# A change to a kernel

A Trainium2 kernel in raw Bass. Each change is traced through the code before it is run; then its result is given, and at the end why.

## The inputs

From the reference program:

~~~python
kernel_name = 'mk_decoder_postln_d1_seqx_r8_197fe4'
~~~

The reference program's inputs, by name, type and shape:

~~~text
x: float32 [16, 56, 256]
ctx_1024: float32 [16, 1500, 128]
L0_attn_Wq: float32 [16, 256, 16]
L0_attn_bq: float32 [16, 16]
L0_attn_Wk: float32 [16, 256, 16]
L0_attn_bk: float32 [16, 16]
L0_attn_Wv: float32 [16, 256, 16]
L0_attn_bv: float32 [16, 16]
L0_attn_Wo: float32 [256, 256]
L0_attn_bo: float32 [256]
L0_xattn_Wq: float32 [256, 2048]
L0_xattn_Wk: float32 [128, 2048]
L0_xattn_Wv: float32 [128, 2048]
L0_xattn_Wo: float32 [2048, 256]
L0_xattn_gq: float32 [128]
L0_xattn_gk: float32 [128]
L0_ffn_proj1: float32 [1024, 256]
L0_ffn_proj1_bias: float32 [1024]
L0_ffn_proj2: float32 [256, 1024]
L0_ffn_proj2_bias: float32 [256]
L0_ffn_gate_w: float32 [256, 8]
~~~

## The kernel

This version passes the check below. Parts that the changes do not touch are left out, as marked.

~~~python
import concourse.bass as bass
from concourse import mybir
from contextlib import ExitStack
F32 = mybir.dt.float32
F32R = mybir.dt.float32r
ALU = mybir.AluOpType
ACT = mybir.ActivationFunctionType
AX = mybir.AxisListType
B, T, E = 16, 56, 256
C, SK = 128, 1500
NH, HD = 16, 16
XH, XD = 16, 128
FF = 1024
P = 128
TOK = B * T
NT = TOK // P
EC = E // P
KT = 12
KP = SK // KT
UH = 8
UW = UH * T
# ... lines 22 to 25 left out
def overlay(nc, name, shape, dt=F32):
    with nc.sbuf_tensor(name, shape, dt) as t:
        return t
def rsqrt_refine(dve, link, y, a, t, gain=1.0):
    link(dve.tensor_tensor(t, y, y, ALU.mult))
    link(dve.tensor_tensor(t, t, a, ALU.mult))
    link(dve.tensor_scalar(t, t, -0.5, 1.5, ALU.mult, ALU.add))
# ... lines 33 to 40 left out
def self_attention(nc, a, ident, gains, x_nat, xT, x1T_hi, x1T_lo, qo, wk_parts, xq_lo, vo_stored):
    ctx = ExitStack()
    with ctx:
        def sb(name, shape, dt=F32):
            return ctx.enter_context(nc.sbuf_tensor(name, shape, dt))
        def sem(name):
            return ctx.enter_context(nc.semaphore(name))
# ... lines 48 to 64 left out
        stat = sb("sa_stat", [P, NT, 6])
        mv = sb("sa_mv", [P, NT, 2])
        rmax = sb("sa_rmax", [P, NP, NH])
        rsum = sb("sa_rsum", [P, 2, NH])
        lna = sb("sa_lna", [P, NT])
        lnl = sb("sa_lnl", [P, NT])
        lny = sb("sa_lny", [P, NT])
        lnt = sb("sa_lnt", [P, NT])
        ps = ctx.enter_context(nc.psum_tensor("sa_ps", [P, 8, 512], F32))
        scratch = qo[:, :, :].rearrange("p h t -> p (h t)")
        xwvT = scratch[:, 0:XH * C].rearrange("p (h c) -> p h c", h=XH)
        xwo = scratch[:, XH * C:XH * (C + E)].rearrange("p (h e) -> p h e", h=XH)
        vo = scratch[:, XH * (C + E):XH * (C + 2 * E)]
        xwq = scratch[:, XH * (C + 2 * E):XH * (C + 2 * E) + EC * XH * XD]
        xq_hi = wk_parts[:, :, :].rearrange("p s n -> p (s n)")
        WQ_PART = EC * XH * XD // PAIRS
# ... lines 81 to 101 left out
        GROUPS = (0, 4), (4, NT)
        block = ctx.enter_context(nc.Block())
        @block.sync
        def _(sp):
# ... lines 106 to 114 left out
            sp.dma_start(xwvT, a.xv_wT.rearrange("(h d) c -> d h c", d=XD)).then_inc(xvo_loaded, 16)
            sp.dma_start(xwo, a.xo_w.rearrange("(h d) e -> d h e", d=XD)).then_inc(xvo_loaded, 16)
            sp.wait_ge(kT_mm, 4)
            sp.dma_start(wo[:, :, :], a.sa_wo.rearrange("(k p) n -> p k n", p=P)).then_inc(o_loaded, 16)
            sp.wait_ge(vo_ready, XH // 4)
            half = XH * E // 2
            sp.dma_start(a.vo.rearrange("p h e -> p (h e)")[:, 0:half], vo[:, 0:half]).then_inc(vo_stored, 16)
            sp.wait_ge(vo_ready, XH // 2)
            sp.dma_start(a.vo.rearrange("p h e -> p (h e)")[:, half:], vo[:, half:]).then_inc(vo_stored, 16)
        @block.gpsimd
        def _(pool):
# ... lines 126 to 128 left out
            def shift(p):
                pr = probs[:, p % NP, :, 0:T]
                pool.wait_ge(max_ready, p + 1)
                pool.tensor_tensor(pr, pr, rmax[:, p % NP, :].unsqueeze(2).broadcast_to([P, NH, T]),
                                   ALU.subtract).then_inc(shifted, 1)
# ... lines 134 to 138 left out
            for p in range(3):
                shift(p)
            norm(0)
            for p in range(PAIRS):
                if p + 1 < PAIRS:
                    norm(p + 1)
                if p + 3 < PAIRS:
                    shift(p + 3)
                if p == 5:
                    pool.wait_ge(x_loaded, 32)
                if p >= 5:
                    for n in ((0, 1, 2), (3, 4), (5, 6))[p - 5]:
                        pool.tensor_tensor(x_nat[:, n, :], x_nat[:, n, :], bo[:, :], ALU.add).then_inc(xb_ready, 1)
        @block.scalar
        def _(act):
# ... lines 154 to 165 left out
            def take_v(m):
# ... lines 167 to 169 left out
                act.activation(vbd[0:T, 4 * m:4 * m + 4, :, 0:HD],
                               ps[0:T, m, :].rearrange("p (b g d) -> p b g d", b=4, d=HD),
                               ACT.Copy).then_inc(v_low, 1)
# ... lines 173 to 176 left out
            def take_pT(p):
# ... lines 178 to 180 left out
                act.activation(pT[:, p % 2, :, :], ps[:, 0:2, :].rearrange("p k (g q) -> p (k g) q", q=P),
                               ACT.Copy).then_inc(pT_ready, 1)
# ... lines 183 to 187 left out
            def take_vo(m):
                act.wait_ge(vo_mm, m + 1)
                act.activation(vo[:, m * 2 * E:(m + 1) * 2 * E], ps[:, 6 + m % 2, :], ACT.Copy).then_inc(vo_ready, 1)
            def table(g):
                tiles = slice(*GROUPS[g])
# ... lines 193 to 196 left out
            def x1T_high(n):
                act.wait_ge(x1T_mm, n + 1)
                act.activation(x1T_hi[:, :, n * P:(n + 1) * P],
                               ps[:, n % 2, 0:EC * P].rearrange("p (k t) -> p k t", k=EC),
                               ACT.Copy).then_inc(hi_ready, 1)
# ... lines 202 to 206 left out
            for p in range(PAIRS):
# ... lines 208 to 212 left out
                part = slice(p * WQ_PART, (p + 1) * WQ_PART)
                act.activation(xq_hi[:, part], xwq[:, part], ACT.Copy).then_inc(xq_hi_ready, 1)
# ... lines 215 to 229 left out
        def _(dve):
# ... lines 231 to 233 left out
            for m in range(4):
                i, n = divmod(m, 2)
                dve.wait_ge(kT_mm, m + 1)
                for par in range(2):
                    dve.tensor_scalar(kT2[:, i, par, n * UW:(n + 1) * UW], ps[:, 4 + m, 0:UW],
                                      bias[:, 1, i:i + 1], parity[:, par:par + 1],
                                      ALU.add, ALU.mult).then_inc(kT_ready, 1)
# ... lines 241 to 245 left out
            def head_rows(p):
# ... lines 247 to 251 left out
                for i in range(EC):
                    for o in range(2):
                        col = 2 * T * i + T * o
                        dve.scalar_tensor_tensor(
                            probs[:, p % NP, 8 * i + o:8 * i + 8:2, 0:T], ps[:, 4:8, col:col + T], HD ** -0.5,
                            causal[:, :].unsqueeze(1).broadcast_to([P, 4, T]), ALU.mult, ALU.add
                        ).then_inc(s_masked, 1)
                dve.wait_ge(s_masked, 4 * (p + 1))
                dve.tensor_reduce(rmax[:, p % NP, :], probs[:, p % NP, :, 0:T], AX.X, ALU.max).then_inc(max_ready, 1)
            def row_sums(p):
# ... lines 262 to 264 left out
                link(dve.tensor_reduce(rsum[:, p % 2, :], probs[:, p % NP, :, 0:T], AX.X, ALU.add))
                dve.reciprocal(rsum[:, p % 2, :], rsum[:, p % 2, :]).then_inc(sum_ready, 1)
            def stats(n):
                dve.wait_ge(o_mm, n + 1)
                dve.wait_ge(xb_ready, n + 1)
                link(dve.tensor_tensor(z[:, n, :], ps[:, 4 + n % 2, 0:E], z[:, n, :], ALU.add))
                link(dve.bn_stats(stat[:, n, :], z[:, n, :]))
                dve.bn_aggr(mv[:, n, :], stat[:, n, :]).then_inc(stat_ready, 1)
            def variances(g):
                tiles = slice(*GROUPS[g])
                dve.wait_ge(stat_ready, tiles.stop)
                dve.tensor_scalar(lna[:, tiles], mv[:, tiles, 1], LN_EPS, None, ALU.add).then_inc(ln_table, 1)
            def normalise(g):
                tiles = slice(*GROUPS[g])
# ... lines 279 to 281 left out
                for n in range(*GROUPS[g]):
                    dve.tensor_scalar(z[:, n, :], z[:, n, :], mv[:, n, 0:1], lny[:, n:n + 1],
                                      ALU.subtract, ALU.mult).then_inc(x1_ready, 1)
            def x1T_low(n):
                dve.wait_ge(hi_ready, n + 1)
                dve.tensor_tensor(x1T_lo[:, :, n * P:(n + 1) * P],
                                  ps[:, n % 2, 0:EC * P].rearrange("p (k t) -> p k t", k=EC),
                                  x1T_hi[:, :, n * P:(n + 1) * P].bitcast(F32), ALU.subtract).then_inc(lo_ready, 1)
# ... lines 290 to 294 left out
            for p in range(PAIRS):
# ... lines 296 to 299 left out
                if p >= 1:
                    part = slice((p - 1) * WQ_PART, p * WQ_PART)
                    dve.wait_ge(xq_hi_ready, p)
                    dve.tensor_tensor(xq_lo[:, part], xwq[:, part], xq_hi[:, part].bitcast(F32), ALU.subtract
# ... lines 304 to 314 left out
            part = slice((PAIRS - 1) * WQ_PART, PAIRS * WQ_PART)
            dve.wait_ge(xq_hi_ready, PAIRS)
            dve.tensor_tensor(xq_lo[:, part], xwq[:, part], xq_hi[:, part].bitcast(F32), ALU.subtract
                              ).then_inc(xq_lo_ready, 1)
            normalise(1)
            for n in range(2, NT):
                x1T_low(n)
        @block.tensor
        def _(pe):
            pe.wait_ge(warm_set, 1)
            for _ in range(WARM):
# ... lines 326 to 348 left out
            def scores(p):
# ... lines 350 to 355 left out
                for e in range(2):
                    b = 2 * p + e
                    for i in range(EC):
                        for r in range(4):
                            rows = slice(32 * r, 32 * r + 32)
# ... lines 361 to 416 left out
            for p in range(3):
                scores(p)
                project_v(p)
            project_v(3)
            for p in range(PAIRS):
                if p + 3 < PAIRS:
                    scores(p + 3)
# ... lines 424 to 431 left out
            for n in range(4, NT):
# ... lines 433 to 442 left out
def query_path(nc, a, ident, gains, x1T_hi, x1T_lo, qo, wk_parts, xq_lo, wk_in, ctxT_in, wk_loaded, ctxT_loaded,
               x_nat, vo_stored):
    ctx = ExitStack()
    with ctx:
        def sb(name, shape, dt=F32):
            return ctx.enter_context(nc.sbuf_tensor(name, shape, dt))
        def sem(name):
            return ctx.enter_context(nc.semaphore(name))
        QH = 4
        wq_hi = wk_parts
        wq_lo = xq_lo[:, :].rearrange("p (k n) -> p k n", k=EC)
        wkT = sb("xq_wkT", [P, XH, C])
        gqk = sb("xq_gqk", [P, 1])
        sq = sb("xq_sq", [P, 2, QH * XD])
        qn = sb("xq_qn", [P, 4, QH, XD])
        qhT = sb("xq_qhT", [P, 2, QH, P])
        ss = sb("xq_ss", [P, 2, QH])
# ... lines 460 to 463 left out
        wkT_loaded = [sem(f"xq_wkT_loaded{i}") for i in range(XH // QH)]
        x1_stored, gains_ready = sem("xq_x1_stored"), sem("xq_gains_ready")
        q_mm, squared, mean_ready, table_ready, qn_ready, dve_chain, act_chain = (
# ... lines 467 to 471 left out
        V = (XH // QH) * NT
        TURN_LAG, QP_LAG = 2, 3
        @block.sync
        def _(sp):
            for i in range(XH // QH):
                heads = slice(i * QH, (i + 1) * QH)
                sp.dma_start(wkT[:, heads, :], a.xk_wT.rearrange("(h d) c -> d h c", d=XD)[:, heads, :]
# ... lines 479 to 487 left out
        def _(pe):
            def project(v):
                n, quarter = divmod(v, XH // QH)
                if v >= 4:
                    pe.wait_ge(qn_ready, v - 3)
                out, rows, cols = ps[:, v % 4, :], slice(n * P, (n + 1) * P), slice(quarter * 512, (quarter + 1) * 512)
# ... lines 494 to 505 left out
            def project_to_ctx(v):
                if v < XH // QH:
# ... lines 508 to 511 left out
                for g in range(QH):
                    mm = pe.matmul(ps[:, 6 + v % 2, g * P:(g + 1) * P], wkT[:, QH * (v % (XH // QH)) + g, :],
# ... lines 514 to 523 left out
        def _(act):
            act.wait_ge(gains_ready, 1)
            for v in range(V + TURN_LAG):
                if v < V:
# ... lines 528 to 530 left out
                    act.activation(sq[:, v % 2, :], ps[:, v % 4, :], ACT.Square).then_inc(squared, 1)
                if v >= TURN_LAG:
# ... lines 533 to 536 left out
                    act.activation(qhT[:, w % 2, :, :], ps[:, 4 + w % 2, :].rearrange("p (g t) -> p g t", g=QH),
                                   ACT.Copy, scale=gqk[:, 0:1]).then_inc(qhT_ready, 1)
                if v < V:
                    act.wait_ge(mean_ready, v + 1)
                    act.activation(lg[:, v % 2, :], ss[:, v % 2, :], ACT.Ln).then_inc(act_chain, 1)
# ... lines 542 to 544 left out
        def _(dve):
            link = linker(dve, dve_chain)
            dve.tensor_tensor(gqk[:, :], gains[:, 0:1], gains[:, 1:2], ALU.mult).then_inc(gains_ready, 1)
            for v in range(V + QP_LAG):
                i = v % 2
                if v < V:
                    dve.wait_ge(squared, v + 1)
                    link(dve.tensor_reduce(ss[:, i, :], sq[:, i, :].rearrange("p (h d) -> p h d", d=XD), AX.X, ALU.add))
                    dve.tensor_scalar(ss[:, i, :], ss[:, i, :], 1.0 / XD, RMS_EPS, ALU.mult, ALU.add
                                      ).then_inc(mean_ready, 1)
                if v >= QP_LAG:
                    w = v - QP_LAG
                    n, quarter = divmod(w, XH // QH)
# ... lines 558 to 560 left out
                    dve.tensor_copy(qo[:, QH * quarter:QH * (quarter + 1), n * P:(n + 1) * P],
                                    ps[:, 6 + w % 2, :].rearrange("p (g t) -> p g t", g=QH)).then_inc(qp_ready, 1)
                if v < V:
                    dve.wait_ge(table_ready, v + 1)
                    link(rsqrt_refine(dve, link, rs[:, i, :], ss[:, i, :], rt[:, i, :]))
                    if v >= 4:
                        dve.wait_ge(qT_mm, v - 3)
                    dve.tensor_tensor(qn[:, v % 4, :, :], ps[:, v % 4, :].rearrange("p (h d) -> p h d", d=XD),
                                      rs[:, i, :].unsqueeze(2).broadcast_to([P, QH, XD]), ALU.mult
                                      ).then_inc(qn_ready, 1)
class Phase:
    def __init__(self, b=None, pair=None, i=0):
        self.b, self.pair, self.i = b, pair, i
    def shift(self, n):
        return Phase(self.b + n) if self.pair is None else Phase(None, self.pair, self.i + n)
# ... lines 576 to 583 left out
    def tokens(self):
        start = self.at(T, 0)
        return slice(start, start + T) if self.pair is None else bass.ds(start, T)
# ... lines 587 to 597 left out
STEPS = 2 * KT
SHIFT_LAG = KT + 2
DEN_LAG = SHIFT_LAG + 1
PV_LAG = SHIFT_LAG + 3
TD = 5
NPR = 6
WH = 6
def pos_s(ph, j):
    h, t = divmod(j, KT)
    if ph.b is not None:
        u = 2 * ph.b + h
        return KT * u + t + (u - 2 + (t > TD) if u >= 2 else 0)
    return ph.at(2 * (KT + 1), (KT + 1) * h + t - 2 + (t > TD))
def pos_d(ph, h):
    if ph.b is not None:
        u = 2 * ph.b + h
        return min(KT * u + TD + 1, STEPS * B) + u - 2
    return ph.at(2 * (KT + 1), (KT + 1) * h + TD - 1)
def bank_s(ph, j):
    h, t = divmod(j, KT)
    return pos_s(ph, j) % 2 if ph.b is not None else (h + t + (t > TD)) % 2
def bank_d(ph, h):
    return pos_d(ph, h) % 2 if ph.b is not None else (h + TD + 1) % 2
def closes(ph, j):
    return j % KT == TD and (ph.b is None or 2 <= 2 * ph.b + j // KT <= 2 * B + 1)
def lagged(ph, j, lag):
    y = j - lag
    return y if ph.b is None or 0 <= STEPS * ph.b + y < STEPS * B else None
def vector_shifts(ph, y):
# ... lines 627 to 632 stand in the diff
    if j == 20:
        return (2, 0) if ph.within(-1, 13) else None
    return (1, j // 4 + 1)
def cross_attention(nc, a, qo, wk_parts, ctxT_in, probs, wk_in, wk_loaded, ctxT_loaded, vo, vo_loaded):
    ctx = ExitStack()
    with ctx:
        def sb(name, shape, dt=F32):
            return ctx.enter_context(nc.sbuf_tensor(name, shape, dt))
        def sem(name):
            return ctx.enter_context(nc.semaphore(name))
        wk_hi, wk_lo = wk_parts[:, 0, :], wk_parts[:, 1, :]
        ctxT_hi = sb("xa_ctxT_hi", [P, 2, KT, KP], F32R)
        ctxT_lo = sb("xa_ctxT_lo", [P, 2, KT, KP], F32R)
        ctx_nat = sb("xa_ctx_nat", [KP, 2, KT, C])
        q_hi = sb("xa_q_hi", [P, 2, UH, T], F32R)
        q_lo = sb("xa_q_lo", [P, 2, UH, T], F32R)
        scores = sb("xa_scores", [P, STEPS, UH, T])
        shifted = sb("xa_shifted", [KP, 2, UW])
        sq = sb("xa_sq", [KP, 2, WH * XD])
        cmax = sb("xa_cmax", [KP, 2, UW])
        gmax = sb("xa_gmax", [KP, 2, UW])
        den = sb("xa_den", [KP, 2, UW])
        rden = sb("xa_rden", [P, UW])
        lden = sb("xa_lden", [P, UW])
        ss = sb("xa_ss", [KP, KT, XH])
        lg = sb("xa_lg", [KP, KT, XH])
        nt = sb("xa_nt", [KP, KT, XH])
        rk = sb("xa_rk", [KP, 2, KT, XH])
        ones = sb("xa_ones", [KP, P])
        spare = sb("xa_spare", [KP, 1])
        k_ps = ctx.enter_context(nc.psum_tensor("xa_k_ps", [P, 2, 2, 512], F32))
        s_ps = ctx.enter_context(nc.psum_tensor("xa_s_ps", [P, 2, 512], F32))
# ... lines 665 to 670 stand in the diff
        hi_ready, lo_ready = sem("xa_hi_ready"), sem("xa_lo_ready")
        qhi_ready, qlo_ready = sem("xa_qhi_ready"), sem("xa_qlo_ready")
        k_done, squared, summed = sem("xa_k_done"), sem("xa_squared"), sem("xa_summed")
        mean_ready, ln_ready, table_ready, rk_ready = (
            sem("xa_mean_ready"), sem("xa_ln_ready"), sem("xa_table_ready"), sem("xa_rk_ready"))
        den_ln, den_table, den_step = (
            sem("xa_den_ln"), sem("xa_den_table"), sem("xa_den_step"))
        newton = sem("xa_newton")
        s_done, s_taken = sem("xa_s_done"), sem("xa_s_taken")
        max_done, gmax_ready = sem("xa_max_done"), sem("xa_gmax_ready")
        shift_done, exp_done, den_done, pv_done = (
            sem("xa_shift_done"), sem("xa_exp_done"), sem("xa_den_done"), sem("xa_pv_done"))
        o_taken = sem("xa_o_taken")
        block = ctx.enter_context(nc.Block())
        def add_den(eng, ph, y):
            hy = (y // KT) % 2
            wait(eng, exp_done, ph.at(STEPS, y + 1))
            if y % KT == 1:
                closing = ph if y > 0 else ph.shift(-1)
                if closing.b is None or 2 * closing.b + hy >= 2:
                    wait(eng, s_done, pos_d(closing, hy) + 1)
                eng.tensor_tensor(den[:, hy, :], probs[0:KP, y % NPR, :], probs[0:KP, (y - 1) % NPR, :], ALU.add
                                  ).then_inc(den_done, 2)
            else:
                wait(eng, den_done, ph.at(STEPS, y))
                eng.tensor_tensor(den[:, hy, :], probs[0:KP, y % NPR, :], den[:, hy, :], ALU.add
                                  ).then_inc(den_done, 1)
        @block.sync
        def _(sp):
            def load_ctxT(ph):
                src = a.ctxT[ph.b] if ph.b is not None else a.ctxT[bass.ds(ph.at(1, 0), 1)].rearrange("o c k -> (o c) k")
                sp.dma_start(ctxT_in[:, ph.parity(), :, :].rearrange("c t p -> c (t p)"), src
                             ).then_inc(ctxT_loaded[ph.parity()], 16)
            def load_nat(ph):
                src = a.ctx[ph.b].rearrange("(p t) c -> p (t c)", t=KT) if ph.b is not None else \
                    a.ctx[bass.ds(ph.at(1, 0), 1)].rearrange("o (p t) c -> (o p) (t c)", t=KT)
                sp.dma_start(ctx_nat[:, ph.parity(), :, :].rearrange("p t c -> p (t c)"), src
                             ).then_inc(nat_loaded[ph.parity()], 16)
            def body(ph):
                if ph.within(-1, 14):
                    wait(sp, pv_done, ph.at(STEPS, 0))
                    load_nat(ph.shift(1))
                if ph.within(-1, 12):
                    wait(sp, hi_ready, ph.at(KT // 2, KT))
                    wait(sp, lo_ready, ph.at(KT // 2, KT))
                    load_ctxT(ph.shift(3))
# ... lines 717 to 721 left out
        def _(pool):
            pool.memset(ones[:, :], 1.0).then_inc(ones_set, 1)
            pool.wait_ge(ones_set, 1)
            def q_low(ph, h):
                pool.wait_ge(qhi_ready, ph.at(2, h + 1))
                pool.tensor_tensor(q_lo[:, h, :, :], qo[:, UH * h:UH * h + UH, ph.tokens()],
                                   q_hi[:, h, :, :].bitcast(F32), ALU.subtract).then_inc(qlo_ready, 1)
            def body(ph):
# ... lines 730 to 732 left out
                for j in range(STEPS):
                    h, t = divmod(j, KT)
                    y = lagged(ph, j, SHIFT_LAG)
                    if y is not None and not vector_shifts(ph, y):
# ... lines 737 to 741 left out
                        pool.tensor_tensor(shifted[:, y % 2, :], score_slot(y), gmax[:, (y // KT) % 2, :],
                                           ALU.subtract).then_inc(shift_done, 1)
# ... lines 744 to 746 left out
                    if ph.within(0, 15) and t == KT - 1:
                        wait(pool, max_done, ph.at(2 * (KT - 1), (KT - 1) * (h + 1)))
                        wait(pool, shift_done, ph.at(STEPS, KT * (h - 1)))
                        pool.tensor_tensor(spare[:, :], ones[:, 0:1], ones[:, 1:2], ALU.mult)
                        pool.partition_all_reduce(gmax[:, h, :], cmax[:, h, :], KP, bass_max
                                                  ).then_inc(gmax_ready, 1)
                    if t == 6 and ph.within(0, 15) and not (ph.b == 15 and h == 1):
                        q_low(ph.shift(h), 1 - h)
            each_phase(pool, body, 14)
        @block.scalar
        def _(act):
            def q_high(ph, h):
                act.activation(q_hi[:, h, :, :], qo[:, UH * h:UH * h + UH, ph.tokens()], ACT.Copy
                               ).then_inc(qhi_ready, 1)
            def split_high(ph, c):
                i = ph.parity()
                act.wait_ge(ctxT_loaded[i], 16 * (ph.b // 2 + 1) if ph.b is not None else
                            ph.pair * 16 + 16 * (ph.i // 2 + 1))
                if ph.within(2, B):
                    act.wait_ge(s_done, pos_s(ph.shift(-2), KT + 2 * c + 1) + 1)
                act.activation(ctxT_hi[:, i, 2 * c:2 * c + 2, :], ctxT_in[:, i, 2 * c:2 * c + 2, :],
                               ACT.Copy).then_inc(hi_ready, 1)
            def body(ph):
                for j in range(STEPS):
                    h, t = divmod(j, KT)
                    if ph.within(-1, 14):
# ... lines 773 to 784 stand in the diff
                    if closes(ph, j):
                        n = ph.at(2, h - 1)
                        act.wait_ge(s_done, pos_d(ph, h) + 1)
                        wait(act, o_taken, ph.at(2, h - 2))
                        act.activation(lden[:, :], s_ps[:, bank_d(ph, h), 0:UW], ACT.Ln).then_inc(den_ln, 1)
                        act.wait_ge(den_ln, n)
                        act.activation(rden[:, :], lden[:, :], ACT.Exp, scale=-1.0).then_inc(den_table, 1)
                    y = lagged(ph, j, SHIFT_LAG)
                    if y is not None:
                        wait(act, shift_done, ph.at(STEPS, y + 1))
                        wait(act, pv_done, ph.at(STEPS, y - NPR + 1))
                        wait(act, den_done, ph.at(STEPS, y - NPR + 1))
                        act.activation(probs[0:KP, y % NPR, :], shifted[:, y % 2, :], ACT.Exp).then_inc(exp_done, 1)
                    for step, ahead, g in ((13, 1, slice(0, 6)), (1, 0, slice(6, 12))):
                        if j == step and ph.shift(ahead).within(0, 15):
                            n = ph.at(2, 3 if ahead else 2)
                            act.wait_ge(mean_ready, n)
                            act.activation(lg[:, g, :], ss[:, g, :], ACT.Ln).then_inc(ln_ready, 1)
                            act.wait_ge(ln_ready, n)
                            act.activation(rk[:, ph.shift(ahead).parity(), g, :], lg[:, g, :], ACT.Exp, scale=-0.5
                                           ).then_inc(table_ready, 1)
                    if t == 4 and ph.within(0, 15) and not (ph.b == 15 and h == 1):
                        if h == 1:
                            act.wait_ge(s_done, pos_s(ph, KT - 1) + 1)
                        elif ph.b != 0:
                            act.wait_ge(s_done, pos_s(ph.shift(-1), STEPS - 1) + 1)
                        q_high(ph.shift(h), 1 - h)
            act.wait_ge(wk_loaded, 16)
            split_high(Phase(0), 0)
            for c in range(4):
                part = slice(c * 512, (c + 1) * 512)
                act.activation(wk_hi[:, part], wk_in[:, part], ACT.Copy).then_inc(wk_hi_ready, 1)
            q_high(Phase(0), 0)
            each_phase(act, body, 14)
        @block.vector
        def _(dve):
            def split_low(ph, c):
                i = ph.parity()
                dve.wait_ge(hi_ready, ph.at(KT // 2, c + 1))
                dve.tensor_tensor(ctxT_lo[:, i, 2 * c:2 * c + 2, :], ctxT_in[:, i, 2 * c:2 * c + 2, :],
                                  ctxT_hi[:, i, 2 * c:2 * c + 2, :].bitcast(F32), ALU.subtract).then_inc(lo_ready, 1)
            def body(ph):
                for j in range(STEPS):
                    h, t = divmod(j, KT)
                    if ph.within(0, 15):
                        wait(dve, s_done, pos_s(ph, j) + 1)
                        if j in (0, 6):
                            dve.wait_ge(rk_ready, ph.at(2, 1 + j // 6))
                        wait(dve, shift_done, ph.at(STEPS, j - STEPS + 1))
                        dve.tensor_tensor(scores[0:KP, j, :, :],
                                          s_ps[0:KP, bank_s(ph, j), 0:UW].rearrange("p (g q) -> p g q", q=T),
                                          rk[:, ph.parity(), t, UH * h:UH * h + UH].unsqueeze(2)
# ... lines 837 to 845 stand in the diff
                        if t == 1:
                            wait(dve, gmax_ready, ph.at(2, h - 1))
                            dve.tensor_tensor(cmax[:, h, :], score_slot(j), score_slot(j - 1), ALU.max
                                              ).then_inc(max_done, 1)
                        else:
                            wait(dve, max_done, ph.at(2 * (KT - 1), (KT - 1) * h + t - 1))
                            dve.tensor_tensor(cmax[:, h, :], score_slot(j), cmax[:, h, :], ALU.max
                                              ).then_inc(max_done, 1)
                    for step, ahead, g in ((13, 1, slice(0, 6)), (1, 0, slice(6, 12))):
                        if not ph.shift(ahead).within(0, 15):
                            continue
                        n = 3 if ahead else 2
                        if j == step:
                            dve.wait_ge(summed, ph.at(STEPS, STEPS + KT if ahead else STEPS))
                            dve.tensor_scalar(ss[:, g, :], ss[:, g, :], 1.0 / XD, RMS_EPS, ALU.mult, ALU.add
                                              ).then_inc(mean_ready, 1)
                        if j == step + 1:
                            dve.wait_ge(table_ready, ph.at(2, n))
                            count = [0]
                            def link(ins):
                                count[0] += 1
                                ins.then_inc(newton, 1)
                                dve.wait_ge(newton, ph.at(6, 3 * (n - 1) + count[0]))
                            rsqrt_refine(dve, link, rk[:, ph.shift(ahead).parity(), g, :], ss[:, g, :], nt[:, g, :],
                                         XD ** -0.5).then_inc(rk_ready, 1)
                    y = lagged(ph, j, SHIFT_LAG)
                    if y is not None and vector_shifts(ph, y):
# ... lines 873 to 876 left out
                        dve.tensor_tensor(shifted[:, y % 2, :], score_slot(y), gmax[:, (y // KT) % 2, :],
                                          ALU.subtract).then_inc(shift_done, 1)
# ... lines 879 to 881 left out
                    if closes(ph, j):
# ... lines 883 to 886 left out
                        dve.scalar_tensor_tensor(rden[:, :], lden[:, :], 2.0, rden[:, :], ALU.subtract, ALU.mult
# ... lines 888 to 890 left out
                        dve.scalar_tensor_tensor(qo[:, UH * h:UH * h + UH, ph.shift(-1).tokens()],
# ... lines 892 to 894 left out
                    if split_at(ph, j):
                        ahead, c = split_at(ph, j)
                        split_low(ph.shift(ahead), c)
            dve.wait_ge(wk_loaded, 16)
            split_low(Phase(0), 0)
            for c in range(4):
                part = slice(c * 512, (c + 1) * 512)
                dve.wait_ge(wk_hi_ready, c + 1)
                dve.tensor_tensor(wk_lo[:, part], wk_in[:, part], wk_hi[:, part].bitcast(F32), ALU.subtract
# ... lines 904 to 906 left out
        def _(pe):
# ... lines 908 to 911 left out
            def project_k(ph, j, c):
                if ph.b == -1 and j < 2:
                    pe.wait_ge(wk_lo_ready, 2 * j + c + 1)
                i, t, cols = ph.shift(1).parity(), j // 2, slice((2 * (j % 2) + c) * 512, (2 * (j % 2) + c + 1) * 512)
                return three(k_ps[0:KP, j % 2, c, :], ctxT_hi[:, i, t, :], ctxT_lo[:, i, t, :],
                             wk_hi[:, cols], wk_lo[:, cols])
            def body(ph):
                for j in range(STEPS):
                    h, t = divmod(j, KT)
                    if ph.within(-1, 14):
# ... lines 922 to 924 left out
                        wait(pe, squared, ph.at(STEPS, STEPS + j - 1))
                        project_k(ph, j, 0)
                    if ph.within(0, 15):
# ... lines 928 to 932 left out
                        three(s_ps[0:KP, bank_s(ph, j), 0:UW], ctxT_hi[:, i, t, :], ctxT_lo[:, i, t, :],
                              q_hi[:, h, :, :].rearrange("p g q -> p (g q)"),
                              q_lo[:, h, :, :].rearrange("p g q -> p (g q)")).then_inc(s_done, 1)
# ... lines 936 to 943 left out
                    if y is not None:
                        ty, hy, of = y % KT, (y // KT) % 2, ph.shift(y // STEPS)
                        if ty == 0:
                            wait(pe, o_taken, ph.at(2, y // KT - 1))
                            if hy == 0:
                                pe.wait_ge(nat_loaded[of.parity()], 16 * (of.b // 2 + 1) if of.b is not None else
                                           of.pair * 16 + 16 * (of.i // 2 + 1))
                        wait(pe, exp_done, ph.at(STEPS, y + 1))
                        pe.matmul(o_ps[:, hy, 0:UW], ctx_nat[:, of.parity(), ty, :], probs[0:KP, y % NPR, :],
# ... lines 953 to 955 left out
def output_and_mlp(nc, a, qo, hT_hi, hT_lo, vo, vo_lo, vo_loaded):
    ctx = ExitStack()
    with ctx:
        def sb(name, shape, dt=F32):
            return ctx.enter_context(nc.sbuf_tensor(name, shape, dt))
        def sem(name):
            return ctx.enter_context(nc.semaphore(name))
        FC = FF // P
        NHB = 4
        vo_hi = sb("om_vo_hi", [P, XH, E], F32R)
        q_hi = sb("om_q_hi", [P, 4, UH, P], F32R)
        q_lo = sb("om_q_lo", [P, 4, UH, P], F32R)
# ... lines 968 to 976 left out
        x1 = sb("om_x1", [P, NT, E])
        z = sb("om_z", [P, NT, E])
        x2T_hi = sb("om_x2T_hi", [P, EC, TOK], F32R)
        x2T_lo = sb("om_x2T_lo", [P, EC, TOK], F32R)
        xb = sb("om_xb", [P, NT, E])
        h_in = sb("om_h", [P, NHB, UW])
        stat = sb("om_stat", [P, NT, 6])
        mv = sb("om_mv", [P, NT, 2])
        lna = sb("om_lna", [P, 2, NT])
        lnl = sb("om_lnl", [P, 2, NT])
        lny = sb("om_lny", [P, 2, NT])
        lnt = sb("om_lnt", [P, 2, NT])
# ... lines 989 to 991 left out
        vo_hi_ready, q_hi_ready, q_lo_ready, w_hi_ready, w_lo_ready = (
            sem("om_vo_hi_ready"), sem("om_q_hi_ready"), sem("om_q_lo_ready"),
            sem("om_w_hi_ready"), sem("om_w_lo_ready"))
        z_mm, stat_ready, ln_a, ln_l, ln_y, x2_ready, xb_ready = (
            sem("om_z_mm"), sem("om_stat_ready"), sem("om_ln_a"),
            sem("om_ln_l"), sem("om_ln_y"), sem("om_x2_ready"), sem("om_xb_ready"))
        x2T_mm, x2T_hi_ready, x2T_lo_ready, h_mm, h_ready, h_hi_ready, h_lo_ready, y_mm, out_ready, stored, dve_chain = (
            sem("om_x2T_mm"), sem("om_x2T_hi_ready"), sem("om_x2T_lo_ready"), sem("om_h_mm"), sem("om_h_ready"),
            sem("om_h_hi_ready"), sem("om_h_lo_ready"), sem("om_y_mm"),
            sem("om_out_ready"), sem("om_stored"), sem("om_dve_chain"))
        GROUPS = ((0, 4), (4, 7)), ((0, 4), (4, 6), (6, 7))
        TURN_BEFORE = 3
        HALF_TILES = (4, NT)
        block = ctx.enter_context(nc.Block())
        def turn_bank(n):
            return 7 if n == NT - 1 else n % 2
        @block.sync
        def _(sp):
            sp.dma_start(x1[:, :, :], a.x1.rearrange("(n p) e -> p n e", p=P)).then_inc(x1_loaded, 16)
            sp.dma_start(ident[:, :], a.ident).then_inc(x1_loaded, 16)
            sp.dma_start(w1[:, :, :], a.w1T.rearrange("(k p) f -> p k f", p=P)).then_inc(w_loaded, 16)
            sp.dma_start(w2[:, :, :], a.w2T.rearrange("(k p) e -> p k e", p=P)).then_inc(w_loaded, 16)
            sp.dma_start(b1[:, :], a.b1).then_inc(b_loaded, 16)
            sp.dma_start(b2[:, :], a.b2.partition_broadcast(P)).then_inc(b_loaded, 16)
            for n in range(NT):
# ... lines 1017 to 1022 stand in the diff
                              vo_hi[:, 2 * c:2 * c + 2, :].bitcast(F32), ALU.subtract).then_inc(vo_lo_ready[c % 2], 1)
        @block.gpsimd
        def _(pool):
            for c in range(1, XH // 2, 2):
                vo_low(pool, c)
            for i, (w, hi, lo) in enumerate(((w1, w1_hi, w1_lo), (w2, w2_hi, w2_lo))):
                pool.wait_ge(w_hi_ready, i + 1)
                pool.tensor_tensor(lo[:, :, :], w[:, :, :], hi[:, :, :].bitcast(F32), ALU.subtract).then_inc(w_lo_ready, 1)
            pool.wait_ge(b_loaded, 32)
            for n in range(NT):
                pool.wait_ge(x2_ready, n + 1)
                pool.tensor_tensor(xb[:, n, :], z[:, n, :], b2[:, :], ALU.add).then_inc(xb_ready, 1)
# ... lines 1035 to 1048 stand in the diff
                tiles = slice(*GROUPS[i][g])
                act.wait_ge(ln_a, count)
                act.activation(lnl[:, i, tiles], lna[:, i, tiles], ACT.Ln).then_inc(ln_l, 1)
                act.wait_ge(ln_l, count)
                act.activation(lny[:, i, tiles], lnl[:, i, tiles], ACT.Exp, scale=-0.5).then_inc(ln_y, 1)
            def x2T_high(n):
                act.wait_ge(x2T_mm, n + 1)
                act.activation(x2T_hi[:, :, n * P:(n + 1) * P],
                               ps[:, turn_bank(n), 0:EC * P].rearrange("p (k t) -> p k t", k=EC),
                               ACT.Copy).then_inc(x2T_hi_ready, 1)
            act.wait_ge(vo_loaded, 16)
            q_high(0)
            q_high(1)
            act.wait_ge(w_loaded, 32)
            for w, hi in ((w1, w1_hi), (w2, w2_hi)):
                act.activation(hi[:, :, :], w[:, :, :], ACT.Copy).then_inc(w_hi_ready, 1)
            for n in range(2, NT):
                q_high(n)
            table(0, 0, 1)
            for n in range(0, 4):
                x2T_high(n)
            table(0, 1, 2)
            act.wait_ge(b_loaded, 32)
            for m in range(2 * FC):
                n, f = divmod(m, FC)
                if m == TURN_BEFORE:
                    for tile in range(4, NT):
                        x2T_high(tile)
                act.wait_ge(h_mm, m + 1)
                if m >= NHB:
                    act.wait_ge(h_lo_ready, m - NHB + 1)
                act.activation(h_in[:, m % NHB, :], ps[:, 2 + m % 4, 0:UW], ACT.Gelu,
                               bias=b1[:, f:f + 1]).then_inc(h_ready, 1)
                if m % 2:
# ... lines 1083 to 1089 stand in the diff
            for g in range(3):
                table(1, g, 3 + g)
        @block.vector
# ... lines 1093 to 1106 stand in the diff
                link(dve.bn_stats(stat[:, n, :], z[:, n, :]))
                dve.bn_aggr(mv[:, n, :], stat[:, n, :]).then_inc(stat_ready, 1)
            def variances(i, g, count):
                tiles = slice(*GROUPS[i][g])
                dve.wait_ge(stat_ready, NT * i + tiles.stop)
                dve.tensor_scalar(lna[:, i, tiles], mv[:, tiles, 1], LN_EPS, None, ALU.add).then_inc(ln_a, 1)
            def normalise(i, g, count):
                tiles = slice(*GROUPS[i][g])
                dve.wait_ge(ln_a, count)
                dve.wait_ge(ln_y, count)
                link(rsqrt_refine(dve, link, lny[:, i, tiles], lna[:, i, tiles], lnt[:, i, tiles]))
                for n in range(*GROUPS[i][g]):
                    dve.tensor_scalar(z[:, n, :], z[:, n, :], mv[:, n, 0:1], lny[:, i, n:n + 1],
                                      ALU.subtract, ALU.mult).then_inc(out_ready if i else x2_ready, 1)
            def x2T_low(n):
                dve.wait_ge(x2T_hi_ready, n + 1)
                dve.tensor_tensor(x2T_lo[:, :, n * P:(n + 1) * P],
                                  ps[:, turn_bank(n), 0:EC * P].rearrange("p (k t) -> p k t", k=EC),
                                  x2T_hi[:, :, n * P:(n + 1) * P].bitcast(F32), ALU.subtract).then_inc(x2T_lo_ready, 1)
            q_low(0)
            q_low(1)
            for n in range(NT):
                if n + 2 < NT:
                    q_low(n + 2)
                if n == 0:
                    dve.wait_ge(x1_loaded, 32)
# ... lines 1133 to 1142 left out
            for m in range(2 * FC):
                n, f = divmod(m, FC)
                if m == TURN_BEFORE:
                    for tile in range(4, NT):
                        x2T_low(tile)
                if m % 2:
                    dve.wait_ge(h_ready, m + 1)
                    link(dve.tensor_copy(hT_hi[:, f, n * UW:(n + 1) * UW], h_in[:, m % NHB, :]))
                else:
                    dve.wait_ge(h_hi_ready, m // 2 + 1)
                dve.tensor_tensor(hT_lo[:, f, n * UW:(n + 1) * UW], h_in[:, m % NHB, :],
                                  hT_hi[:, f, n * UW:(n + 1) * UW].bitcast(F32), ALU.subtract).then_inc(h_lo_ready, 1)
            for n in range(NT):
                dve.wait_ge(xb_ready, n + 1)
                stats(1, n, (6, 7, 0, 1)[n % 4], y_mm, xb)
                for g in range(3):
                    if n == GROUPS[1][g][1] - 1:
                        variances(1, g, 3 + g)
                        normalise(1, g, 3 + g)
        @block.tensor
        def _(pe):
            def three(out, l_hi, l_lo, r_hi, r_lo, first, last):
                pe.matmul(out, l_hi, r_hi, start=first, stop=False)
                pe.matmul(out, l_hi, r_lo, start=False, stop=False)
                return pe.matmul(out, l_lo, r_hi, start=False, stop=last)
            def project_out(n):
# ... lines 1169 to 1177 stand in the diff
                    mm = three(ps[:, 4 + n % 4, 0:E], q_hi[:, m, h % UH, :], q_lo[:, m, h % UH, :],
                               vo_hi[:, h, :], vo_lo[:, h, :], h == 0, h == XH - 1)
                mm.then_inc(z_mm, 1)
            def turn(n):
                pe.wait_ge(x2_ready, n + 1)
                if 2 <= n < NT - 1:
                    pe.wait_ge(x2T_lo_ready, n - 1)
                for k in range(EC):
                    mm = pe.transpose(ps[:, turn_bank(n), k * P:(k + 1) * P], z[:, n, k * P:(k + 1) * P], ident[:, :])
                mm.then_inc(x2T_mm, 1)
            def up(n):
                pe.wait_ge(x2T_lo_ready, HALF_TILES[n])
                if n == 0:
                    pe.wait_ge(stat_ready, 6)
                    pe.wait_ge(w_lo_ready, 2)
                for f in range(FC):
                    m = n * FC + f
                    if m == TURN_BEFORE:
                        for tile in range(4, NT):
                            turn(tile)
                    if m >= 4:
                        pe.wait_ge(h_ready, m - 3)
                    for k in range(EC):
                        cols = slice(n * UW, (n + 1) * UW)
                        mm = three(ps[:, 2 + m % 4, 0:UW], w1_hi[:, k, f * P:(f + 1) * P],
                                   w1_lo[:, k, f * P:(f + 1) * P], x2T_hi[:, k, cols], x2T_lo[:, k, cols],
                                   k == 0, k == EC - 1)
                    mm.then_inc(h_mm, 1)
            for n in range(NT - 1):
# ... lines 1207 to 1210 left out
            project_out(NT - 1)
            up(0)
            up(1)
            for n in range(NT):
                pe.wait_ge(h_lo_ready, FC if n < 3 else 2 * FC)
                if n >= 4:
                    pe.wait_ge(stat_ready, NT + n - 3)
                rows = slice(n * P, (n + 1) * P)
# ... lines 1219 to 1224 left out
def program(nc, a):
    with ExitStack() as outer:
        vo_loaded = outer.enter_context(nc.semaphore("vo_loaded"))
        with ExitStack() as ctx:
            qo = ctx.enter_context(nc.sbuf_tensor("qo", [P, XH, TOK], F32))
            vo = overlay(nc, "vo", [P, XH, E])
            wk_parts = ctx.enter_context(nc.sbuf_tensor("wk_parts", [P, 2, XH * XD], F32R))
            ctxT_in = ctx.enter_context(nc.sbuf_tensor("ctxT_in", [P, 2, KT, KP], F32))
            probs = ctx.enter_context(nc.sbuf_tensor("probs", [P, NPR, UW], F32))
            wk_in = probs[:, :, :].rearrange("p n q -> p (n q)")[:, 0:XH * XD]
# ... lines 1235 to 1238 left out
            with nc.sbuf_tensor("x1T_lo", [P, EC, TOK], F32R) as x1T_lo, \
                    nc.sbuf_tensor("x1T_hi", [P, EC, TOK], F32R) as x1T_hi, \
                    nc.sbuf_tensor("xq_lo", [P, EC * XH * XD], F32R) as xq_lo, \
                    nc.sbuf_tensor("x_nat", [P, NT, E], F32) as x_nat, \
                    nc.sbuf_tensor("ident", [P, P], F32) as ident, nc.sbuf_tensor("gains", [P, 2], F32) as gains:
                self_attention(nc, a, ident, gains, x_nat, xT, x1T_hi, x1T_lo, qo, wk_parts, xq_lo, vo_stored)
                query_path(nc, a, ident, gains, x1T_hi, x1T_lo, qo, wk_parts, xq_lo, wk_in, ctxT_in, wk_loaded,
                           ctxT_loaded, x_nat, vo_stored)
            cross_attention(nc, a, qo, wk_parts, ctxT_in, probs, wk_in, wk_loaded, ctxT_loaded, vo, vo_loaded)
        hT_hi = outer.enter_context(nc.sbuf_tensor("hT_hi", [P, FF // P, TOK], F32R))
        hT_lo = outer.enter_context(nc.sbuf_tensor("hT_lo", [P, FF // P, TOK], F32R))
        vo_lo = outer.enter_context(nc.sbuf_tensor("vo_lo", [P, XH, E], F32R))
        output_and_mlp(nc, a, qo, hT_hi, hT_lo, vo, vo_lo, vo_loaded)
def kernel(**inputs):
# ... lines 1253 to 1264 left out
    host = {
# ... lines 1266 to 1268 left out
        "ctxT": ctx.reshape(B, KP, KT, C).transpose(0, 3, 2, 1).reshape(B, C, SK),
# ... lines 1270 to 1290 left out
    a.vo = nc.dram_tensor("vo_scratch", (P, XH, E), F32, kind="Internal").ap()
# ... lines 1292 to 1294 left out
~~~

## The check

Each version is built for the chip and then run in the instruction-level simulator with its race detector on. The run must end, and the outputs must be finite and agree with the reference within bounds. A version can fail by a data race, a semaphore race, a deadlock, NaN or inf, wrong values, a read of memory that it has not written, or a refusal by the build. The simulator fills memory that was never written with NaN and refuses most reads of bytes that still belong to an earlier tile. The race detector takes semaphore waits and drains, with what follows from them, as order. Queue order serves between TensorE's matmuls and transposes, except in the row-tile case below; on another engine it does not order a compute instruction's write after an earlier compute instruction's read, whatever the distance. It also counts as data races, when nothing orders them, two engines on one PSUM bank and 32-partition quadrant, reads included; two matmuls from different row tiles of one tiling mode into one bank and quadrant; and two Pool instructions in which different Q7 cores both read or both write the same 16 partitions, the cores being counted from each operand's start partition. A wait on an engine's compute instruction covers its earlier compute instructions. Most reads of SBUF or PSUM bytes last written under another tensor's name are refused, padding included.

## Change 1, to the kernel above

~~~diff
--- before.py
+++ after.py
@@ -627,6 +627,8 @@
     return ph.b is not None and (ph.b == B - 1 and y % 4 != 3 or ph.b == B)
 def vector_adds(ph, y):
     return ph.b is not None and ph.b == B and y % 2 == 1
+def vector_heads(ph):
+    return UH if ph.b == -1 else WH
 def split_at(ph, j):
     if j % 4 or not ph.within(-1, 14):
         return None
@@ -665,6 +667,10 @@
         o_ps = ctx.enter_context(nc.psum_tensor("xa_o_ps", [P, 2, 512], F32))
         def score_slot(j):
             return scores[0:KP, j % STEPS, :, :].rearrange("p h q -> p (h q)")
+        def squares(ph, j):
+            if ph.b == -1:
+                return scores[0:KP, KT + 4 * (j % 2):KT + 4 * (j % 2) + 3, :, :].rearrange("p s h q -> p (s h q)")[:, 0:UH * XD]
+            return sq[:, j % 2, :]
         wk_hi_ready, wk_lo_ready, ones_set = (
             sem("xa_wk_hi_ready"), sem("xa_wk_lo_ready"), sem("xa_ones_set"))
         nat_loaded = [sem(f"xa_nat_loaded{i}") for i in range(2)]
@@ -773,12 +779,13 @@
                         wait(act, k_done, ph.at(STEPS, STEPS + j + 1))
                         wait(act, summed, ph.at(STEPS, STEPS + j - 1))
                         k_cols = k_ps[0:KP, j % 2, :, :].rearrange("p k n -> p (k n)")
-                        for g in range(WH, UH):
+                        for g in range(vector_heads(ph), UH):
                             head = UH * (j % 2) + g
                             own = k_cols[:, g * XD:(g + 1) * XD]
                             act.activation(own, own, ACT.Square,
                                            accum_out=ss[:, j // 2, head:head + 1])
-                        act.activation(sq[:, j % 2, :], k_cols[:, 0:WH * XD], ACT.Square).then_inc(squared, 1)
+                        act.activation(squares(ph, j), k_cols[:, 0:vector_heads(ph) * XD], ACT.Square
+                                       ).then_inc(squared, 1)
                     if split_at(ph, j):
                         ahead, c = split_at(ph, j)
                         split_high(ph.shift(ahead), c)
@@ -837,9 +844,10 @@
                                           .broadcast_to([KP, UH, T]), ALU.mult).then_inc(s_taken, 1)
                     if (ph.within(-1, 14) and j >= 1) or (ph.within(0, 15) and j == 0):
                         i = (j - 1) % STEPS
+                        of = ph if j >= 1 else ph.shift(-1)
                         dve.wait_ge(squared, ph.at(STEPS, STEPS + j))
-                        dve.tensor_reduce(ss[:, i // 2, UH * (i % 2):UH * (i % 2) + WH],
-                                          sq[:, i % 2, :].rearrange("p (g d) -> p g d", d=XD), AX.X, ALU.add
+                        dve.tensor_reduce(ss[:, i // 2, UH * (i % 2):UH * (i % 2) + vector_heads(of)],
+                                          squares(of, i).rearrange("p (g d) -> p g d", d=XD), AX.X, ALU.add
                                           ).then_inc(summed, 1)
                     if ph.within(0, 15) and t >= 1:
                         dve.wait_ge(s_taken, pos_s(ph, j) + 1)
@@ -1017,6 +1025,16 @@
                 sp.wait_ge(out_ready, n + 1)
                 sp.dma_start(a.out[n * P:(n + 1) * P, :], z[:, n, :]).then_inc(stored, 16)
             sp.wait_ge(stored, 16 * NT)
+        def q_pieces(n):
+            heads = UH if n else UH // 2
+            out = []
+            for piece in range(XH // heads):
+                h = piece * heads
+                m, g = (2 * n + h // UH) % 4, slice(h % UH, h % UH + heads)
+                out.append((q_hi[:, m, g, :], q_lo[:, m, g, :], qo[:, h:h + heads, n * P:(n + 1) * P], piece))
+            return out
+        def q_piece_count(n, h):
+            return 2 * n + 3 + h // UH if n else h // (UH // 2) + 1
         def vo_low(eng, c):
             eng.wait_ge(vo_hi_ready, c + 1)
             eng.tensor_tensor(vo_lo[:, 2 * c:2 * c + 2, :], vo[:, 2 * c:2 * c + 2, :],
@@ -1035,14 +1053,12 @@
         @block.scalar
         def _(act):
             def q_high(n):
-                for s in range(2):
-                    m = 2 * n + s
+                for hi, _, src, piece in q_pieces(n):
                     if n >= 2:
                         act.wait_ge(z_mm, n - 1)
-                    act.activation(q_hi[:, m % 4, :, :], qo[:, UH * s:UH * s + UH, n * P:(n + 1) * P],
-                                   ACT.Copy).then_inc(q_hi_ready, 1)
+                    act.activation(hi, src, ACT.Copy).then_inc(q_hi_ready, 1)
                     if n == 0:
-                        for c in range(4 * s, 4 * s + 4):
+                        for c in (2 * piece, 2 * piece + 1):
                             act.activation(vo_hi[:, 2 * c:2 * c + 2, :], vo[:, 2 * c:2 * c + 2, :],
                                            ACT.Copy).then_inc(vo_hi_ready, 1)
             def table(i, g, count):
@@ -1083,7 +1099,7 @@
                     continue
                 act.wait_ge(h_ready, m + 1)
                 if m == 0:
-                    act.wait_ge(q_lo_ready, 2 * NT)
+                    act.wait_ge(q_lo_ready, q_piece_count(NT - 1, XH - 1))
                 act.activation(hT_hi[:, f, n * UW:(n + 1) * UW], h_in[:, m % NHB, :], ACT.Copy
                                ).then_inc(h_hi_ready, 1)
             act.preload_act_table_set(TABLES)
@@ -1093,14 +1109,11 @@
         def _(dve):
             link = linker(dve, dve_chain)
             def q_low(n):
-                for s in range(2):
-                    m = 2 * n + s
-                    dve.wait_ge(q_hi_ready, m + 1)
-                    dve.tensor_tensor(q_lo[:, m % 4, :, :], qo[:, UH * s:UH * s + UH, n * P:(n + 1) * P],
-                                      q_hi[:, m % 4, :, :].bitcast(F32), ALU.subtract).then_inc(q_lo_ready, 1)
+                for hi, lo, src, piece in q_pieces(n):
+                    dve.wait_ge(q_hi_ready, q_piece_count(n, 0) + piece)
+                    dve.tensor_tensor(lo, src, hi.bitcast(F32), ALU.subtract).then_inc(q_lo_ready, 1)
                     if n == 0:
-                        for c in range(4 * s, 4 * s + 4, 2):
-                            vo_low(dve, c)
+                        vo_low(dve, 2 * piece)
             def stats(i, n, bank, done, other):
                 dve.wait_ge(done, n + 1)
                 link(dve.tensor_tensor(z[:, n, :], ps[:, bank, 0:E], other[:, n, :], ALU.add))
@@ -1169,9 +1182,9 @@
                 if n >= 4:
                     pe.wait_ge(stat_ready, n - 3)
                 for h in range(XH):
-                    if h % UH == 0:
-                        pe.wait_ge(q_hi_ready, 2 * n + h // UH + 1)
-                        pe.wait_ge(q_lo_ready, 2 * n + h // UH + 1)
+                    if h % (UH // 2) == 0:
+                        pe.wait_ge(q_hi_ready, q_piece_count(n, h))
+                        pe.wait_ge(q_lo_ready, q_piece_count(n, h))
                     if n == 0:
                         pe.wait_ge(vo_lo_ready[(h // 2) % 2], h // 4 + 1)
                     m = (2 * n + h // UH) % 4
~~~

### Trace

1. The hunks in order.
 - `vector_heads(ph)`: 8 for `ph.b == -1`, otherwise `WH` = 6.
 - `squares(ph, j)`: for b = -1, a view of `scores` slots 12-14 (even j) or 16-18 (odd j), cut to 1024 columns. Otherwise `sq[:, j % 2, :]`.
 - ACT body: the accumulate loop starts at `vector_heads(ph)`, and the wide Square writes `squares(ph, j)`. Touches `k_ps`, `ss`, `scores`, `squared`.
 - DVE body: the reduce takes width and source from `of`, the phase that produced index i. Touches `ss`, `scores`, `summed`.
 - `q_pieces`, `q_piece_count`: tile 0 is cut into 4 pieces of 4 heads, the other tiles into 2 of 8.
 - ACT `q_high`, the wait at m == 0, DVE `q_low` and the PE waits of `project_out` use the new counts. Touches `q_hi`, `q_lo`, `vo_hi`, `vo_lo`, `q_hi_ready`, `q_lo_ready`.

2. Shape of the scratch view. `scores` is [P, 24, 8, 56], so three slots hold 3·448 = 1344 words and 1024 are taken. The even view covers slots 12-14 and the odd one 16-18, which are disjoint and inside 24. Source `k_cols[:, 0:1024]` is the full two banks of `k_ps[0:KP, j % 2]`. The old source of 768 columns also crossed into the second bank. The output is F32 in SBUF and starts at partition 0, so the operands are legal for ScalarE. The reduce reads [125, 8, 128] into [125, 8] and the sizes match. With 8 heads, `range(8, 8)` is empty and no accumulate runs.

3. Reuse of the scratch inside phase -1. ACT waits `summed` at `ph.at(STEPS, STEPS + j - 1)` = j - 1. At j = 2 that is 1, so reduce i = 0 has finished with slots 12-14. At j = 3 it is 2, covering i = 1. At j = 23 it is 22, covering i = 21, the previous odd user. DVE reads i = j - 1 after `dve.wait_ge(squared, ph.at(STEPS, STEPS + j))` = j, so the write of index j - 1 is complete. Both directions close.

4. Hand-over at phase 0. At j = 0, `of = ph.shift(-1)` is Phase(-1), i = 23, width 8, source slots 16-18; the wait is `squared` ≥ 24, ACT's last Square of phase -1. At j = 1, `of = ph`, i = 0, width 6, source `sq[:, 0]`, which ACT wrote in phase 0. Producer and consumer agree. For pair phases `b` is None, so both helpers take the ordinary branch. Could a pair phase be the successor of phase -1? `closes` returns true for every pair phase at t == TD, which fits only u ≥ 2, so b ≥ 1, and the shifted phase is never -1.

5. Does the real score write collide with the scratch? DVE writes `scores[0:KP, 12]` in phase 0 at j = 12, while it read slots 12-14 itself (i = 22, phase -1 j = 23) and slots 16-18 at phase 0 j = 0. Queue order on DVE does not order a write after an earlier read, so a wait is needed. At phase 0, j = 1, step 1 with ahead 0 runs `dve.wait_ge(summed, ... STEPS)` = 24. Increments of `summed` are 23 in phase -1 and the 24th at phase 0 j = 0, so both reads are complete before j = 12. ACT's writes are ordered through `squared`. Pool and DVE read score slots for shifting only from y = 0, at phase 0 j = 14, and each slot is rewritten before that use. Slots 15 and 19-23 are untouched.

6. `ss` columns 6 and 7 of each half. In phase -1 they now come from DVE. Coverage: i = 0..23 writes rows i // 2 with 8 columns each, giving 12 × 16, all filled. The mean step at phase -1 j = 13 waits `summed` ≥ 12, so rows 0-5 are done; rows 6-11 wait for 24. ACT's next write to row 0, at phase 0 j = 0, waits `summed` ≥ 23, whose increment comes from the reduce at phase -1 j = 23; a wait on a DVE instruction covers its earlier ones, so the mean and Newton steps of j = 13 and 14 are included. Row 6 at phase 0 j = 12 waits for 35, beyond the Newton steps of j = 2. No pair is left open.

7. PE reuse of `k_ps`: `wait(pe, squared, ...)` ≥ j - 1 follows the only remaining ACT reader of each slot pair. The old in-place writes to `k_ps` vanish in phase -1, which removes accesses without removing a wait. Could the earlier first write to `scores` meet a leftover DMA of the previous block? The ends of those blocks are left out; no printed line puts an outstanding access there.

8. Piece arithmetic. n = 0: heads = 4, h = 0, 4, 8, 12 give m = 0, 0, 1, 1 and g = 0:4, 4:8, 0:4, 4:8. n = 1: m = 2, 3. n = 2: m = 0, 1. n = 6: m = 12 % 4 = 0 and 1. PE's `m = (2 * n + h // UH) % 4` with `h % UH` selects the same storage. Counts: tile 0 gives 1-4 and tile n gives 2n+3 and 2n+4, so n = 1 gives 5 and 6 and n = 6 gives 15 and 16. The total is 4 + 12 = 16, equal to `q_piece_count(6, 15)` = 12 + 3 + 1. DVE waits `q_piece_count(n, 0) + piece`: 1..4, then 5, 6. PE at n = 0 waits 1, 2, 3, 4 at h = 0, 4, 8, 12; at n ≥ 1, h = 4 repeats a wait already met.

9. `vo` chunks. ACT after piece p converts c = 2p, 2p + 1, so all of 0..7 in ascending order and `vo_hi_ready` ≥ c + 1 keeps its meaning. DVE takes c = 0, 2, 4, 6 and pool the odd ones. PE at h = 4 needs `vo_lo_ready[0]` ≥ 2, which is chunk 2, produced after piece 1. In a deadlock check, ACT in `q_high(0)` waits on nothing downstream, DVE and pool wait on ACT only and PE on all three, so no cycle forms. `vo_lo` may lie on the bytes of `vo`, both 16 KiB after a 57344-byte region; each chunk is overwritten only after `vo_hi_ready` says ACT has read it, and ACT's later reads are of other chunks.

10. Reuse of `q_hi` and `q_lo`. At n = 2 ACT overwrites m = 0 after `z_mm` ≥ 1. That increment follows PE's wait for `q_lo_ready` ≥ 4, so every DVE read of the four pieces is done, and PE's reads too. DVE's `q_lo` rewrite waits `q_hi_ready` ≥ 7, raised after that same `z_mm` wait. At n = 3 the two pieces of n = 1 are covered by `z_mm` ≥ 2 and PE's `q_lo_ready` ≥ 6.

11. `hT_hi`/`hT_lo`, 28672 bytes each, take 57344 bytes, the size of `qo`, so they sit on it. ACT's first `hT_hi` write waits for 16, all DVE reads of `qo`. DVE's first `hT_lo` write at m = 0 follows `h_hi_ready` ≥ 1, which follows that wait. The line uses the new total.

12. Weighing. Counts, slots and reuse waits agree in both halves of the change. The riskiest new access is the score write into slot 12 over DVE's own squares read; `dve.wait_ge(summed, ... STEPS)` at phase 0 j = 1 closes it. A pass is expected, with small doubt from the omitted block ends.

Verdict before the run: it passes the check (chance of passing: 91 in 100).

### Result

The version passed the check.

## Why change 1 passed

A near version failed with a data race:

~~~text
RaceCondition: Single-core race (core 0)
WRITE(xa_scores) without proper synchronization with prior op READ(xa_scores) which is DVE instruction #386, but this WRITE is only synchronized with DVE instructions through #384.
Prior Instruction I-5090 : DVE TensorReduce wait:S[xa_squared]>=23 out=[dt.float32@xa_ss_set+176:[[192, 125], [1, 8]]] in=[dt.float32@xa_scores_set:[[10752, 125], [128, 8], [1, 128]]] op=AluOpType.add axis=AxisListType.X  update:S[xa_summed]++1
[cut]
~~~

From that version to this one:

~~~diff
--- before.py
+++ after.py
@@ -670,5 +670,5 @@
         def squares(ph, j):
             if ph.b == -1:
-                return scores[0:KP, 4 * (j % 2):4 * (j % 2) + 3, :, :].rearrange("p s h q -> p (s h q)")[:, 0:UH * XD]
+                return scores[0:KP, KT + 4 * (j % 2):KT + 4 * (j % 2) + 3, :, :].rearrange("p s h q -> p (s h q)")[:, 0:UH * XD]
             return sq[:, j % 2, :]
         wk_hi_ready, wk_lo_ready, ones_set = (
~~~

The easiest place to break is DVE's score write over squares that DVE itself has just reduced. For `ph.b == -1` the scratch is slots 12 to 14 and 16 to 18 of `scores`. The last two reduces are i = 22 in phase -1 at j = 23, and i = 23 in phase 0 at j = 0. The first score write into those slots is slot 12 in phase 0 at j = 12. By then DVE has passed `dve.wait_ge(summed, ph.at(STEPS, STEPS + KT if ahead else STEPS))` at j = 1, which is 24, so all 24 reduces are complete.

The near version had no `KT +`, so its even scratch began at slot 0. The message's prior read fits i = 22: it waits for `xa_squared` >= 23, reads from offset 0 and writes `ss` at +176, which is 11 × 16. The conflicting write is likely slot 0 in phase 0 at j = 0, ahead of the wait for 24; the message does not name it, but says it is synchronized only through #384, before read #386. The shift by `KT` puts the wait between read and overwrite.

The deciding rule is the check's: queue order on DVE does not order a write after an earlier read. The message shows it applied.

On a chip. No chip run of this version is shown, and a pass in the simulator leaves that open.

The trace in hindsight. The forecast was right. Step 5 decided it: it set the last reads at phase -1 j = 23 and phase 0 j = 0, counted 23 increments plus a 24th, and placed the wait for 24 at phase 0 j = 1, before the write at j = 12. The near run fails for want of that order. Step 7 left the ends of the earlier blocks open, since they are left out, and the pass settles that doubt for the simulator. Step 9's "may lie on the bytes" of `vo` was a guess at placement; its ordering argument, through `vo_hi_ready`, holds either way.

To carry over. When a big buffer is borrowed as scratch in a prologue, find the first ordinary write to each borrowed slot and check that a semaphore wait or an explicit drain covering the last scratch read comes before it, even when both run on DVE.
